# A change to a kernel

A Trainium2 kernel in Tile for eight cores. Each change is traced through the code before it is run; then its result is given, and at the end why.

## The inputs

From the reference program:

~~~python
kernel_name = 'mk_audio_tower_d2_tok_audfeat512_r4_1dc763'
~~~

The reference program's inputs, by name, type and shape, before any split over the cores:

~~~text
x: bfloat16 [64, 256, 64]
L0_tok_weight: bfloat16 [128, 192]
L0_tok_bias: bfloat16 [1, 128]
L0_attn_W_v: bfloat16 [128, 128]
L0_attn_W_theta: bfloat16 [128, 128]
L0_ffn_Wq: bfloat16 [1024, 128]
L0_ffn_bq: bfloat16 [1024]
L0_ffn_keys: bfloat16 [8, 2, 128, 64]
L0_ffn_w_down_embed: bfloat16 [16384, 128]
L0_ffn_w_up_embed: bfloat16 [16384, 128]
L1_attn_Wq: bfloat16 [128, 512]
L1_attn_Wk: bfloat16 [128, 512]
L1_attn_Wv: bfloat16 [128, 512]
L1_attn_Wo: bfloat16 [512, 128]
L1_attn_bo: bfloat16 [128]
L1_ffn_attn_w: bfloat16 [128, 1]
L1_ffn_attn_b: bfloat16 [1]
L1_ffn_gate_w: bfloat16 [128, 8]
L1_ffn_gate_b: bfloat16 [8]
L1_ffn_w1: bfloat16 [8, 128, 512]
L1_ffn_b1: bfloat16 [8, 512]
L1_ffn_w2: bfloat16 [8, 512, 128]
L1_ffn_b2: bfloat16 [8, 128]
~~~

## The kernel

This version passes the check below. Parts that the changes do not touch are left out, as marked.

~~~python
import numpy as np
import ml_dtypes
import concourse.bass as bass
import concourse.tile as tile
from concourse import mybir
BF = mybir.dt.bfloat16
F32 = mybir.dt.float32
I32 = mybir.dt.int32
U32 = mybir.dt.uint32
ALU = mybir.AluOpType
ACTF = mybir.ActivationFunctionType
AX = mybir.AxisListType
PSUM = bass.MemoryType.PSUM
DRAM = bass.MemoryType.DRAM
# ... lines 15 to 20 stand in the diff
    def __init__(self, tc, ins, outs):
        self.tc, self.nc, self.ins, self.outs = tc, tc.nc, ins, outs
    def const(self, arr, dt, name):
        nc = self.nc
        t = self.wp.tile(list(arr.shape), dt, name=name)
        src = nc.inline_tensor(arr, name="c_" + name)
        nc.scalar.dma_start(out=t[:], in_=src[tuple(slice(None) for _ in arr.shape)])
        return t
    def pin(self):
        self.nc.scalar.preload_act_table_set("natural_log_exp_and_others")
    def bankpair(self):
        return self.psX.tile([128, 2, 512], F32, name="px2")
    def bank(self, dt=F32):
        return self.psM.tile([128, 512 if dt == F32 else 1024], dt, name="pm")
    def scratch(self, dt=F32):
        return self.psX.tile([128, 1024 if dt == F32 else 2048], dt, name="px2")
    def bankc(self, dt=F32):
        return self.psC.tile([128, 512 if dt == F32 else 1024], dt, name="pc")
# ... lines 39 to 55 stand in the diff
        nc.vector.tensor_tensor(out=out[:, lo:hi], in0=xc[:, 0:n], in1=rs[:, 0:n], op=ALU.mult)
    def run(self):
        tc, nc, ins = self.tc, self.nc, self.ins
        from contextlib import ExitStack
        with ExitStack() as es:
            P = lambda **k: es.enter_context(tc.tile_pool(**k))
            T = dict(reuse_waits="tile")
            self.wp = P(name="w", bufs=1)
            self.dp = P(name="dram", bufs=1, space=DRAM)
            self.lp = P(name="lnp", bufs=2, **T)
            self.ip = P(name="gidx", bufs=1, **T)
            self.gp = P(name="g", bufs=4, **T)
            self.gt2 = P(name="g2", bufs=2, **T)
            with ExitStack() as ds:
# ... lines 70 to 77 stand in the diff
                    for _ in zip(self.front(0), self.front(1)):
# ... lines 79 to 107 stand in the diff
            if next(c, None) is not None:
                live.append(c)
        self.live = live
        if self.gchunks and self.gpos <= self.clock and not self.live:
            self.start_chunk()
# ... lines 113 to 117 left out
    def flush(self, n):
        while self.gchunks and self.gchunks[0][0] < n:
            self.clock = max(self.clock, self.gpos)
            self.step()
        while self.live:
# ... lines 123 to 155 stand in the diff
        self.identf = self.const(np.eye(128).astype(np.float32), F32, "identf")
        self.wdn, self.wu = [], self.pw.tile([128, 128, 128], BF, name="wu")
        wd = ins["L0_ffn_w_down_embed"].rearrange("(i j) d -> i j d", j=128)
        wu = ins["L0_ffn_w_up_embed"].rearrange("(i j) d -> i j d", j=128)
# ... lines 160 to 166 stand in the diff
        self.iota = self.pw.tile([128, 128, CP], BF, name="iota")
        nc.gpsimd.iota(self.iota[:], [[1, 128], [0, CP]], base=0, channel_multiplier=0, allow_small_or_imprecise_dtypes=True)
    def load_back(self):
        nc, ins, wp = self.nc, self.ins, self.bw
# ... lines 171 to 176 left out
        self.aw = []
        for k in "qkv":
            t = wp.tile([128, 512], BF, name="aw" + k)
# ... lines 180 to 183 left out
        self.wp, keep = wp, self.wp
# ... lines 185 to 189 left out
        self.wp = keep
# ... lines 191 to 203 left out
        pt = self.bank(BF)
# ... lines 205 to 213 left out
        nc.tensor.matmul(pa[:, 128:136], self.ones[0:1, 0:128], self.fgb[:], start=True, stop=True)
        self.gbb = wp.tile([128, 8], F32, name="gbb")
        nc.vector.tensor_copy(out=self.gbb[:], in_=pa[:, 128:136])
        self.xn1 = wp.tile([128, N], BF, name="xn1")
        self.xn2 = wp.tile([128, N], BF, name="xn2")
# ... lines 219 to 227 stand in the diff
        nc.tensor.transpose(pt[:, 256:384], self.wv0[:, 0, :], self.identb[:])
        nc.tensor.transpose(pt[:, 384:512], self.wv0[:, 1, :], self.identb[:])
        nc.vector.tensor_copy(out=self.wt1[:], in_=pt[:, 0:128])
        nc.vector.tensor_copy(out=self.wt2[:], in_=pt[0:64, 128:256])
# ... lines 232 to 242 stand in the diff
        for j in range(4):
# ... lines 244 to 251 stand in the diff
        nc.tensor.matmul(ph[:, 0:HALF], self.wt1[:], s1[:].rearrange("p b n -> p (b n)"), start=True, stop=False)
        nc.tensor.matmul(ph[:, 0:HALF], self.wt2[:], s2[:].rearrange("p b n -> p (b n)"), start=False, stop=False)
        nc.tensor.matmul(ph[:, 0:HALF], self.tb[:], self.ones[0:1, 0:HALF], start=False, stop=True)
        nc.vector.tensor_copy(out=h[:, lo:hi], in_=ph[:, 0:HALF])
# ... lines 256 to 262 stand in the diff
            nc.tensor.matmul(pv[0:S, j // 2, (j % 2) * 256:(j % 2) * 256 + 256], xn[:, b * S:b * S + S], self.wtv[:], start=True, stop=True)
        nc.scalar.copy(tv[:, 0:2, :], pv[0:S, 0, :].rearrange("p (a b) -> p a b", a=2))
        nc.vector.tensor_copy(out=tv[:, 2:4, :], in_=pv[0:S, 1, :].rearrange("p (a b) -> p a b", a=2))
        yield
# ... lines 267 to 273 stand in the diff
            b = hf * 4 + j
            o = po[:, j * S:j * S + S]
            nc.tensor.matmul(o, tv[:, j, 128:256], self.onesS[:], start=True, stop=False)
            nc.tensor.matmul(o, kv[:, j, :], xn[:, b * S:b * S + S], start=False, stop=True)
        nc.vector.tensor_tensor(out=h[:, lo:hi], in0=h[:, lo:hi], in1=po[:, 0:HALF], op=ALU.add)
        yield
        for _ in self.layernorm(h, q, lo, hi):
            yield
# ... lines 282 to 295 stand in the diff
        for g in range(2):
            pm = self.bankpair()
            for j in range(4):
                hh = g * 4 + j
# ... lines 300 to 305 left out
        for g in range(2):
# ... lines 307 to 312 left out
            nc.scalar.copy(bias[:, g * 4:g * 4 + 4, :, :], pm[0:1].rearrange("p c (a b) -> p a c b", a=4))
        self.M, self.bias = M, bias
    def build_tables(self):
        nc = self.nc
        tv = self.table[:, :].rearrange("(i j) (s d) -> i j s d", j=128, s=2)
# ... lines 318 to 333 stand in the diff
        bf = self.bias[:].rearrange("d h c e -> d (h c e)")
        v = sp.tile([128, 8, 2, 8], F32, name="v16")
        for j in range(4):
# ... lines 337 to 355 left out
        for (a0, na, nb, o) in ((0, 1, 8, 0), (1, 1, 4, 8), (2, 2, 2, 12), (4, 4, 1, 16)):
# ... lines 357 to 359 left out
            if na == 1:
                A = lambda t: t.to_broadcast([T, 8, nb])
# ... lines 362 to 380 left out
        code = self.ip.tile([128, 8, 8], I32, name="code%d" % n0)
# ... lines 382 to 384 left out
        self.code = code
    def soft(self, name, n):
        nc = self.nc
        ex = self.ip.tile([128, n, 8, 8], F32, name="ex" + name)
        nc.gpsimd.memset(ex[:], 0.0)
        return ex
    def softmax(self, ex, n):
        nc = self.nc
        nc.scalar.activation(out=ex[:], in_=ex[:], func=ACTF.Exp)
        es = self.sp.tile([128, n, 8], F32, name="es%d" % n)
        nc.vector.tensor_reduce(out=es[:], in_=ex[:], axis=AX.X, op=ALU.add)
        nc.vector.reciprocal(out=es[:], in_=es[:])
        wt = self.sp.tile([128, n, 64], BF, name="wt%d" % n)
        nc.vector.tensor_tensor(out=wt[:].rearrange("p r (h k) -> p r h k", h=8), in0=ex[:], in1=es[:].unsqueeze(3).to_broadcast([128, n, 8, 8]), op=ALU.mult)
        return wt
    def gather_idx(self, n0, T, code):
        nc, sp = self.nc, self.sp
        P = T // 2
        cw = sp.tile([128, 64], F32, name="cw")
        nc.vector.tensor_copy(out=cw[0:T, :].rearrange("p (h k) -> p h k", h=8), in_=code[0:T])
        pt = self.scratch()
        nc.tensor.transpose(pt[0:64, 0:T], cw[0:T, :], self.identf[0:T, 0:T])
        idx = self.ip.tile([128, 64], U32, name="idx%d" % n0)
        pv = pt[0:64, 0:T].rearrange("p (a t) -> p a t", t=2)
        for t in range(2):
            nc.vector.tensor_copy(out=idx[t * 64:t * 64 + 64, 0:P], in_=pv[:, :, t])
        return idx
    def gather_wm(self, n0, T, wt, idx):
        nc, sp = self.nc, self.sp
        P = T // 2
        wm = self.ip.tile([128, 64, 2], BF, name="wm%d" % n0)
        nc.vector.memset(wm[:], 0.0)
        pt = self.scratch(BF)
        nc.tensor.transpose(pt[0:64, 0:T], wt[0:T, :], self.identb[0:T, 0:T])
# ... lines 419 to 430 stand in the diff
        gt = self.gt2.tile([128, CH, 128], BF, name="gt")
        nc.scalar.copy(gt[:, 0:n, :], pg[:, 0:n * 128].rearrange("p (a b) -> p a b", b=128))
        yield 1
        pxo = self.bank()
        px, po = pxo[:, 0:2 * n], pxo[:, 32:32 + 2 * n]
        for j in range(n):
            nc.tensor.matmul(px[:, 2 * j:2 * j + 2], gt[:, j, :], self.q[:, n0 + 2 * j:n0 + 2 * j + 2], start=True, stop=True)
        ge = self.gt2.tile([128, 2 * CH], BF, name="ge")
        if self.in_back:
            x = self.gt2.tile([128, 2 * CH], F32, name="gex")
            u = self.gt2.tile([128, 2 * CH], F32, name="geu")
            x, u = x[:, 0:2 * n], u[:, 0:2 * n]
            nc.vector.tensor_copy(out=x, in_=px)
            nc.vector.tensor_tensor(out=u, in0=x, in1=x, op=ALU.mult)
            nc.vector.tensor_scalar(out=u, in0=u, scalar1=0.044715, scalar2=1.0, op0=ALU.mult, op1=ALU.add)
            nc.vector.tensor_tensor(out=u, in0=u, in1=x, op=ALU.mult)
            nc.scalar.activation(out=u, in_=u, func=ACTF.Exp, scale=-2.0 * float(np.sqrt(2.0 / np.pi)))
            nc.vector.tensor_scalar(out=u, in0=u, scalar1=1.0, scalar2=None, op0=ALU.add)
            nc.vector.reciprocal(out=u, in_=u)
            nc.vector.tensor_tensor(out=ge[:, 0:2 * n], in0=u, in1=x, op=ALU.mult)
        else:
            nc.scalar.activation(out=ge[:, 0:2 * n], in_=px, func=ACTF.Gelu_apprx_tanh)
        yield 1
        V = self.gt2.tile([128, 2 * CH], BF, name="V")
        nc.vector.tensor_tensor(out=V[:, 0:2 * n], in0=ge[:, 0:2 * n], in1=wm[:, c0:c0 + n, :].rearrange("p a t -> p (a t)"), op=ALU.mult)
# ... lines 456 to 463 stand in the diff
        ij = sp.tile([128, 2, 64], I32, name="ij")
        cf = code[0:T].rearrange("p h k -> p (h k)")
        nc.vector.tensor_scalar(out=ij[0:T, 0, :], in0=cf, scalar1=7, scalar2=None, op0=ALU.logical_shift_right)
        nc.vector.tensor_scalar(out=ij[0:T, 1, :], in0=cf, scalar1=127, scalar2=None, op0=ALU.bitwise_and)
        cw = sp.tile([128, 2, 64], BF, name="cwb")
        nc.vector.tensor_copy(out=cw[0:T], in_=ij[0:T])
        pt = self.bank(BF)
        nc.tensor.transpose(pt[:, 0:T], cw[0:T].rearrange("p a b -> p (a b)"), self.identb[0:T, 0:T])
        ijw = self.ip.tile([128, 3, 64], BF, name="ijw%d" % n0)
        for k in range(2):
            pv = pt[k * 64:k * 64 + 64, 0:T].rearrange("p (a t) -> p a t", t=2)
            for t in range(2):
                nc.vector.tensor_copy(out=ijw[t * 64:t * 64 + 64, k, 0:P], in_=pv[:, :, t])
        return ijw
    def dense_w(self, T, wt, ijw):
        nc = self.nc
        P = T // 2
        pt = self.bank(BF)
        nc.tensor.transpose(pt[0:64, 0:T], wt[0:T, :], self.identb[0:T, 0:T])
        pv = pt[0:64, 0:T].rearrange("p (a t) -> p a t", t=2)
        for t in range(2):
            nc.vector.tensor_copy(out=ijw[t * 64:t * 64 + 64, 2, 0:P], in_=pv[:, :, t])
    def dense_x(self, n0, T, gx):
        nc = self.nc
        for j0 in range(0, 128, 8):
            ps = self.bankpair()
            for j in range(8):
                nc.tensor.matmul(ps[:, j // 4, (j % 4) * T:(j % 4 + 1) * T], self.wdT[:, j0 + j, :], self.q[:, n0:n0 + T], start=True, stop=True)
            nc.scalar.activation(out=gx[:, 0:T, j0:j0 + 8].rearrange("p n (a j) -> p a j n", a=2), in_=ps[:, :, 0:4 * T].rearrange("p a (j n) -> p a j n", n=T), func=ACTF.Gelu_apprx_tanh)
            yield 1
# ... lines 494 to 501 stand in the diff
        nc.vector.tensor_tensor(out=A[:, :, 0:cn], in0=io, in1=bc(0), op=ALU.is_equal)
        yield
        nc.vector.tensor_tensor(out=A[:, :, 0:cn], in0=A[:, :, 0:cn], in1=bc(2), op=ALU.mult)
        yield
        nc.vector.tensor_tensor(out=Bm[:, :, 0:cn], in0=io, in1=bc(1), op=ALU.is_equal)
    def g_matmul(self, k, c0, g0, n, AB):
        A, Bm = AB
        pg = self.bankpair()
        for j in range(n):
            for t in range(2):
                pr = slice(t * 64, t * 64 + 64)
                self.nc.tensor.matmul(pg[:, t, j * 128:(j + 1) * 128], A[pr, :, g0 + j], Bm[pr, :, g0 + j], start=True, stop=True)
        return pg
    def g_evac(self, pg, n, direct):
# ... lines 516 to 522 stand in the diff
        r0 = 2 * (c0 + g0)
        gv = self.gx[k][:, r0:r0 + 2 * n, :]
        if direct:
            gv = gv.rearrange("p (j t) e -> p j t e", t=2)
        self.nc.vector.tensor_tensor(out=gv, in0=src, in1=gv, op=ALU.mult)
    def up(self, k):
        nc = self.nc
        n0, T = DT[k]
        po = self.bankc()
        for j in range(128):
# ... lines 533 to 579 stand in the diff
                pass
            AB = {chunks[0]: self.AB}
            groups = []
# ... lines 583 to 590 stand in the diff
                    if oh is not None:
                        for _ in oh:
                            pass
                    oh = None
                    if ci + 1 < len(chunks):
# ... lines 596 to 602 stand in the diff
                prev = (src, k, c0, g0, n, direct)
                last = i + 1 == len(groups) or groups[i + 1][0] != ci
                if last and oh is not None:
                    for _ in oh:
                        pass
                    oh = None
                if i + 1 < len(groups):
                    nx = groups[i + 1]
# ... lines 611 to 633 stand in the diff
            for u in ups:
                for _ in u:
                    pass
# ... lines 637 to 680 stand in the diff
        ls = slice(l0, l0 + S)
        pqv = self.bankpair()
        nc.tensor.matmul(pqv[0:S, 0, :], xs, self.aw[0][:], start=True, stop=True)
        nc.tensor.matmul(pqv[0:S, 1, :], xs, self.aw[2][:], start=True, stop=True)
# ... lines 685 to 696 left out
        pt = self.bank(BF)
# ... lines 698 to 730 left out
        nc.scalar.copy(at[:, :, ls], pa[:, 0:344].rearrange("p (c n) -> p c n", c=4)[:, :, 0:S])
        yield 1
    def gate(self, b0, b1):
        nc, sp = self.nc, self.sp
# ... lines 735 to 742 stand in the diff
        gt = ps[0:S, 0, 128:128 + 8 * nb].rearrange("p (b e) -> p b e", e=8)
        for b in range(nb):
            xb = xn[:, lo + b * S:lo + b * S + S]
# ... lines 746 to 748 left out
        for b in range(nb):
            nc.tensor.matmul(gt[:, b, :], xn[:, lo + b * S:lo + b * S + S], self.fgw[:], start=True, stop=True)
        m = sp.tile([128, 1], F32, name="fm")
        nc.vector.tensor_reduce(out=m[0:PB], in_=a, axis=AX.X, op=ALU.max)
# ... lines 753 to 758 stand in the diff
        pt = self.bank()
# ... lines 760 to 765 stand in the diff
        z = z[:, 0:nb]
        gl = sp.tile([128, 4, 8], F32, name="fgl")
        gl = gl[:, 0:nb]
        bc = lambda ap: ap.to_broadcast([128, nb, 8])
# ... lines 770 to 775 stand in the diff
        ge = sp.tile([128, 4, 8], F32, name="fge")
# ... lines 777 to 793 stand in the diff
        n, nb = hi - lo, b1 - b0
# ... lines 795 to 801 stand in the diff
                hs = slice(lo + b * S, lo + b * S + S)
                nc.vector.scalar_tensor_tensor(out=self.h[:, hs], in0=eo[:, bs], scalar=self.gates[:, b0 + b, e:e + 1], in1=self.h[:, hs], op0=ALU.mult, op1=ALU.add)
        def first(e, c2):
            ps = self.bankpair()
            for a in range(2):
                c = c2 * 2 + a
                nc.tensor.matmul(ps[:, a, 0:n], self.w1[:, e, c * 128:(c + 1) * 128], xs, start=True, stop=True)
            return ps
        units = [(e, c2) for e in range(8) for c2 in range(2)]
# ... lines 811 to 817 stand in the diff
            for a in range(2):
                c = c2 * 2 + a
                nc.scalar.activation(out=ht[:, c, 0:n], in_=ps[:, a, 0:n], func=ACTF.Gelu, bias=self.b12[:, e * 4 + c:e * 4 + c + 1])
            if c2 == 0 and prev is not None:
                finish(*prev)
            if c2 == 1:
                p2 = self.bank()
                for c in range(4):
                    nc.tensor.matmul(p2[:, 0:n], self.w2[:, e * 4 + c, :], ht[:, c, 0:n], start=(c == 0), stop=(c == 3))
                prev = (e, p2)
# ... lines 828 to 834 stand in the diff
        for j in range(f):
            nc.tensor.transpose(pt[0:S, j * 128:(j + 1) * 128], hv[:, j, :], self.identb[:])
        mine = self.bw.tile([128, f * 128], BF, name="mine%d" % b0)
        every = self.bw.tile([128, 8, f * 128], BF, name="every%d" % b0)
# ... lines 839 to 841 left out
        with tc.collective(replica_groups=[list(range(8))], shared_outs=[every[:]], sems=1) as cc:
            (recv,) = cc.sems
            cc.remote_dma_broadcast_einops(every[:], mine[:], remote_sem=recv, repeat="R p f -> S p R f")
# ... lines 845 to 853 stand in the diff
~~~

## The check

Each version is built for the chip and then run in the instruction-level simulator with its race detector on. The run must end, and the outputs must be finite and agree with the reference within bounds. A version can fail by a data race, a semaphore race, a deadlock, NaN or inf, wrong values, a read of memory that it has not written, or a refusal by the build. The simulator fills memory that was never written with NaN and refuses most reads of bytes that still belong to an earlier tile. Tile gives a tile its slot at its first write; tiles of one tag take their slots in the order in which the code first writes them, while other ready work may be reordered; a deadlock over slots is found when the kernel is built.

## Change 1, to the kernel above

~~~diff
--- before.py
+++ after.py
@@ -15,6 +15,14 @@
 B, S, D = 8, 85, 128
 N = B * S
 HALF = 4 * S
+CP, CH = 12, 8
+DT = [(0, 106), (106, 106), (212, 106), (318, 108)]
+GT = [(425, 128), (552, 128)]
+DEND = 425
+GXB = 108 * 128 * 2
+GROUPS = [(0, 5), (5, 8)]
+GMAX = 5 * S
+TX = 108
 def input_shard_spec():
     return {"x": (("core_a", "core_b", "hbm"), None, None)}
 class K:
@@ -39,17 +47,17 @@
     def layernorm(self, h, out, lo, hi):
         nc = self.nc
         n = hi - lo
-        hb = self.lp.tile([128, HALF], BF, name="ln_hb")
+        hb = self.lp.tile([128, GMAX], BF, name="ln_hb")
         nc.scalar.copy(hb[:, 0:n], h[:, lo:hi])
         ps = self.bankpair()
         mp, vp = ps[:, 0, 0:n], ps[:, 1, 0:n]
         nc.tensor.matmul(mp, self.onesd[:], hb[:, 0:n], start=True, stop=True)
-        xc = self.lp.tile([128, HALF], F32, name="ln_xc")
+        xc = self.lp.tile([128, GMAX], F32, name="ln_xc")
         nc.vector.tensor_tensor(out=xc[:, 0:n], in0=h[:, lo:hi], in1=mp, op=ALU.subtract)
         yield
         nc.scalar.activation(out=hb[:, 0:n], in_=xc[:, 0:n], func=ACTF.Square)
         nc.tensor.matmul(vp, self.onesd[:], hb[:, 0:n], start=True, stop=True)
-        rs = self.lp.tile([128, HALF], F32, name="ln_rs")
+        rs = self.lp.tile([128, GMAX], F32, name="ln_rs")
         yield
         nc.scalar.activation(out=rs[:, 0:n], in_=vp, func=ACTF.Ln, bias=self.eps[:])
         nc.scalar.activation(out=rs[:, 0:n], in_=rs[:, 0:n], func=ACTF.Exp, scale=-0.5)
@@ -70,8 +78,9 @@
                 D = lambda **k: ds.enter_context(tc.tile_pool(**k))
                 self.pw = D(name="pw", bufs=1, **T)
                 self.sp = D(name="ps", bufs=2, **T)
-                with (tc.tile_pool(name="fw", bufs=1, **T) as self.fw, tc.tile_pool(name="fs", bufs=2, **T) as self.fs,
-                      tc.tile_pool(name="wdn", bufs=4, **T) as self.wdp, tc.tile_pool(name="il", bufs=3, **T) as self.ilp, ExitStack() as pst):
+                self.ap = D(name="arena", bufs=1, **T)
+                self.fo = 0
+                with ExitStack() as pst:
                     self.psum(pst, "f", 2, 2, 2)
                     self.setup()
                     self.front_weights()
@@ -79,29 +88,22 @@
                         pass
                     self.peer_weights()
                     self.build_tables()
-                self.gxp = D(name="gx", bufs=2, **T)
-                self.op = D(name="oh", bufs=2, **T)
                 with ExitStack() as pst:
                     self.psum(pst, "d", 3, 1, 1)
                     self.dense()
             with tc.tile_pool(name="bw", bufs=1, **T) as self.bw, tc.tile_pool(name="bs", bufs=4, **T) as self.sp, ExitStack() as pst:
-                self.psum(pst, "b", 2, 2, 2)
+                self.psum(pst, "b", 3, 2, 0)
                 self.load_back()
                 with tc.manual_schedule(engines={mybir.EngineType.PE, mybir.EngineType.Activation, mybir.EngineType.DVE}):
-                    (a0, a1), (b0, b1) = GROUPS
-                    self.drive(self.back(a0, a1))
-                    self.flush(N)
-                    for _ in self.experts(a0, a1):
-                        pass
-                    for _ in self.back(b0, b1):
-                        pass
-                    for _ in self.experts(b0, b1):
-                        pass
-    def drive(self, gen):
-        for cost in gen:
-            self.clock += cost
-            if cost:
-                self.step()
+                    self.back()
+    def fa(self, shape, dt, name):
+        size = int(np.prod(shape[1:])) * (2 if dt == BF else 4)
+        t = self.ap.tile(shape, dt, name=name, offset=self.fo)
+        self.fo += (size + 31) // 32 * 32
+        assert self.fo <= GXB
+        return t
+    def at(self, shape, dt, name, off):
+        return self.ap.tile(shape, dt, name=name, offset=off)
     def step(self):
         live = []
         for c in self.live:
@@ -123,33 +125,34 @@
             self.step()
     def psum(self, stack, tag, x, m, c):
         for n, b in (("psX", x), ("psM", m), ("psC", c)):
-            setattr(self, n, stack.enter_context(self.tc.tile_pool(name=n + tag, bufs=b, space=PSUM, reuse_waits="tile")))
+            if b:
+                setattr(self, n, stack.enter_context(self.tc.tile_pool(name=n + tag, bufs=b, space=PSUM, reuse_waits="tile")))
     def setup(self):
         tc, nc, ins, wp = self.tc, self.nc, self.ins, self.wp
         bf = ml_dtypes.bfloat16
         self.pin()
-        self.xt = [self.fw.tile([S, 4, 192], BF, name="xt%d" % k) for k in range(2)]
+        self.xt = [self.fa([S, 4, 192], BF, "xt%d" % k) for k in range(2)]
         for k in (1, 0):
             nc.sync.dma_start(out=self.xt[k][:], in_=ins["x"][4 * k:4 * k + 4, 0:255, :].rearrange("b (n t) d -> n b (t d)", t=3))
-        self.tw = self.fw.tile([128, 192], BF, name="tw")
+        self.tw = self.fa([128, 192], BF, "tw")
         nc.scalar.dma_start(out=self.tw[:], in_=ins["L0_tok_weight"][:, :])
         self.identb = self.const(np.eye(128).astype(bf), BF, "identb")
-        self.wv0 = self.fw.tile([128, 2, 128], BF, name="wv0")
+        self.wv0 = self.fa([128, 2, 128], BF, "wv0")
         nc.scalar.dma_start(out=self.wv0[:, 0, :], in_=ins["L0_attn_W_theta"][:, :])
         nc.scalar.dma_start(out=self.wv0[:, 1, :], in_=ins["L0_attn_W_v"][:, :])
-        self.tb = self.fw.tile([1, 128], BF, name="tb")
+        self.tb = self.fa([1, 128], BF, "tb")
         nc.scalar.dma_start(out=self.tb[:], in_=ins["L0_tok_bias"][:, :])
         self.onesd = wp.tile([128, 128], BF, name="onesd")
         nc.vector.memset(self.onesd[:], 1.0 / 128)
-        self.ones = wp.tile([128, HALF], BF, name="ones")
+        self.ones = wp.tile([128, GMAX], BF, name="ones")
         nc.vector.memset(self.ones[:], 1.0)
         self.eps = wp.tile([128, 1], F32, name="eps")
         nc.vector.memset(self.eps[:], 1e-5)
-        self.keys = self.fw.tile([128, 16, 64], BF, name="keys")
+        self.keys = self.fa([128, 16, 64], BF, "keys")
         nc.sync.dma_start(out=self.keys[:], in_=ins["L0_ffn_keys"].rearrange("h c e f -> e (h c) f"))
-        self.pwq = self.fw.tile([128, 8, 128], BF, name="pwq")
+        self.pwq = self.fa([128, 8, 128], BF, "pwq")
         nc.sync.dma_start(out=self.pwq[:], in_=ins["L0_ffn_Wq"].rearrange("(h p) d -> p h d", p=128))
-        self.pbq = self.fw.tile([8, 128], BF, name="pbq")
+        self.pbq = self.fa([8, 128], BF, "pbq")
         nc.scalar.dma_start(out=self.pbq[:], in_=ins["L0_ffn_bq"].rearrange("(h p) -> h p", p=128))
         self.codes = wp.tile([128, 128], I32, name="codes")
         nc.gpsimd.iota(self.codes[:], [[1, 128]], base=0, channel_multiplier=0)
@@ -160,7 +163,7 @@
         for c in range(8):
             js = slice(c * 16, c * 16 + 16)
             nc.sync.dma_start(out=self.wu[:, js, :], in_=wu[:, js, :])
-            t = self.wdp.tile([128, 16, 128], BF, name="wdn")
+            t = self.at([128, 16, 128], BF, "wdn%d" % c, GXB + 4096 * c)
             nc.sync.dma_start(out=t[:], in_=wd[:, js, :])
             self.wdn.append(t)
         self.table = self.dp.tile([16384, 256], BF, name="table")
@@ -219,9 +222,9 @@
         self.gates = wp.tile([128, 8, 8], F32, name="gates")
     def front_weights(self):
         nc = self.nc
-        self.wt1 = self.fw.tile([128, 128], BF, name="wt1")
-        self.wt2 = self.fw.tile([64, 128], BF, name="wt2")
-        self.wtv = self.fw.tile([128, 256], BF, name="wtv")
+        self.wt1 = self.fa([128, 128], BF, "wt1")
+        self.wt2 = self.fa([64, 128], BF, "wt2")
+        self.wtv = self.fa([128, 256], BF, "wtv")
         pt = self.bank(BF)
         nc.tensor.transpose(pt[:, 0:128], self.tw[:, 0:128], self.identb[:])
         nc.tensor.transpose(pt[0:64, 128:256], self.tw[:, 128:192], self.identb[:])
@@ -232,11 +235,11 @@
         nc.scalar.copy(self.wtv[:], pt[:, 256:512])
         self.h = self.wp.tile([128, N], F32, name="h")
         self.q = self.wp.tile([128, N], BF, name="q")
-        self.xn0 = self.fw.tile([128, N], BF, name="xn0")
-        self.onesS = self.fw.tile([S, S], BF, name="onesS")
+        self.xn0 = self.fa([128, N], BF, "xn0")
+        self.onesS = self.fa([S, S], BF, "onesS")
         nc.vector.memset(self.onesS[:], 1.0 / S)
     def front(self, hf):
-        nc, sp = self.nc, self.fs
+        nc = self.nc
         h, q, xn = self.h, self.q, self.xn0
         lo, hi = hf * HALF, hf * HALF + HALF
         p1, p2 = self.bank(BF), self.bankc(BF)
@@ -244,8 +247,8 @@
             nc.tensor.transpose(p1[:, j * 86:j * 86 + S], self.xt[hf][:, j, 0:128], self.identb[0:S, 0:S])
             nc.tensor.transpose(p2[0:64, j * 86:j * 86 + S], self.xt[hf][:, j, 128:192], self.identb[0:S, 0:S])
         yield
-        s1 = sp.tile([128, 4, S], BF, name="s1")
-        s2 = sp.tile([64, 4, S], BF, name="s2")
+        s1 = self.fa([128, 4, S], BF, "s1%d" % hf)
+        s2 = self.fa([64, 4, S], BF, "s2%d" % hf)
         nc.vector.tensor_copy(out=s1[:], in_=p1[:, 0:344].rearrange("p (b n) -> p b n", b=4)[:, :, 0:S])
         nc.scalar.copy(s2[:], p2[0:64, 0:344].rearrange("p (b n) -> p b n", b=4)[:, :, 0:S])
         ph = self.bank()
@@ -256,7 +259,7 @@
         yield
         for _ in self.layernorm(h, xn, lo, hi):
             yield
-        tv = sp.tile([S, 4, 256], BF, name="tv")
+        tv = self.fa([S, 4, 256], BF, "tv%d" % hf)
         pv = self.bankpair()
         for j in range(4):
             b = hf * 4 + j
@@ -267,7 +270,7 @@
         pk = self.bank()
         for j in range(4):
             nc.tensor.matmul(pk[:, j * 128:j * 128 + 128], tv[:, j, 0:128], tv[:, j, 128:256], start=True, stop=True)
-        kv = sp.tile([128, 4, 128], BF, name="kv")
+        kv = self.fa([128, 4, 128], BF, "kv%d" % hf)
         nc.scalar.mul(kv[:], pk[:].rearrange("p (a b) -> p a b", a=4), 1.0 / (S * float(np.sqrt(128.0))))
         po = self.bankc()
         for j in range(4):
@@ -282,14 +285,14 @@
         yield
     def peer_weights(self):
         nc, wp = self.nc, self.wp
-        kt = self.fw.tile([128, 8, 128], BF, name="kt")
+        kt = self.fa([128, 8, 128], BF, "kt")
         pt = self.bankc(BF)
         for hh in range(8):
             nc.tensor.transpose(pt[:, hh * 128:(hh + 1) * 128], self.keys[:, 2 * hh:2 * hh + 2, :].rearrange("e c f -> e (c f)"), self.identb[:])
         nc.vector.tensor_copy(out=kt[:], in_=pt[:].rearrange("p (a b) -> p a b", a=8))
         pb = self.bank(BF)
         nc.tensor.transpose(pb[:, 0:8], self.pbq[:], self.identb[0:8, 0:8])
-        bq = self.fw.tile([128, 8], BF, name="bqT")
+        bq = self.fa([128, 8], BF, "bqT")
         nc.vector.tensor_copy(out=bq[:], in_=pb[:, 0:8])
         M = self.pw.tile([128, 8, 2, 128], BF, name="M")
         bias = self.pw.tile([1, 8, 2, 128], BF, name="bias")
@@ -318,16 +321,16 @@
         self.wdT = self.pw.tile([128, 128, 128], BF, name="wdT")
         for c in range(8):
             js = slice(c * 16, c * 16 + 16)
-            il = self.ilp.tile([128, 16, 2, 128], BF, name="il")
+            il = self.at([128, 16, 2, 128], BF, "il%d" % (c % 2), GXB + 32768 + 8192 * (c % 2))
             nc.vector.tensor_copy(out=il[:, :, 0, :], in_=self.wdn[c][:])
             nc.vector.tensor_copy(out=il[:, :, 1, :], in_=self.wu[:, js, :])
             nc.gpsimd.dma_start(out=tv[:, js, :, :], in_=il[:])
-            for k in range(2):
-                pt = self.bankc(BF)
-                for j in range(8):
-                    nc.tensor.transpose(pt[:, j * 128:(j + 1) * 128], self.wdn[c][:, k * 8 + j, :], self.identb[:])
-                dst = self.wdT[:, c * 16 + k * 8:c * 16 + k * 8 + 8, :]
-                nc.scalar.copy(dst, pt[:].rearrange("p (a b) -> p a b", b=128))
+    def wdt_unit(self, c):
+        nc = self.nc
+        pt = self.scratch(BF)
+        for j in range(16):
+            nc.tensor.transpose(pt[:, j * 128:(j + 1) * 128], self.wdn[c][:, j, :], self.identb[:])
+        nc.scalar.copy(self.wdT[:, c * 16:c * 16 + 16, :], pt[:].rearrange("p (a b) -> p a b", b=128))
     def route(self, n0, T, ex):
         nc, sp = self.nc, self.sp
         Mf = self.M[:].rearrange("d h c e -> d (h c e)")
@@ -419,12 +422,18 @@
         pv = pt[0:64, 0:T].rearrange("p (a t) -> p a t", t=2)
         for t in range(2):
             nc.vector.tensor_copy(out=wm[t * 64:t * 64 + 64, 0:P, t], in_=pv[:, :, t])
-        return [(n0 + 2 * c0, min(CH, P - c0), idx, wm, c0) for c0 in range(0, P, CH)]
-    def gather_chunk(self, n0, n, idx, wm, c0):
+        skip = 1 if n0 == GT[1][0] else 0
+        return [(n0 + 2 * c0, min(CH, P - c0), idx, wm, c0, skip if c0 == 0 else 0) for c0 in range(0, P, CH)]
+    def gather_chunk(self, n0, n, idx, wm, c0, skip):
         nc = self.nc
         g = self.gp.tile([128, CH, 256], BF, name="g")
         for j in range(n):
-            nc.gpsimd.indirect_dma_start(out=g[:, j, :], out_offset=None, in_=self.table[:, :], in_offset=bass.IndirectOffsetOnAxis(ap=idx[:, c0 + j:c0 + j + 1], axis=0))
+            off = bass.IndirectOffsetOnAxis(ap=idx[:, c0 + j:c0 + j + 1], axis=0)
+            if n0 == GT[0][0]:
+                nc.gpsimd.indirect_dma_start(out=g[:, j, 0:128], out_offset=None, in_=self.ins["L0_ffn_w_down_embed"][:, :], in_offset=off)
+                nc.gpsimd.indirect_dma_start(out=g[:, j, 128:256], out_offset=None, in_=self.ins["L0_ffn_w_up_embed"][:, :], in_offset=off)
+            else:
+                nc.gpsimd.indirect_dma_start(out=g[:, j, :], out_offset=None, in_=self.table[:, :], in_offset=off)
         pg = self.bank(BF)
         for j in range(n):
             nc.tensor.transpose(pg[:, j * 128:(j + 1) * 128], g[:, j, 0:128], self.identb[:])
@@ -456,8 +465,8 @@
         yield 1
         for j in range(n):
             nc.tensor.matmul(po[:, 2 * j:2 * j + 2], g[:, j, 128:256], V[:, 2 * j:2 * j + 2], start=True, stop=True)
-        hv = self.h[:, n0:n0 + 2 * n]
-        nc.vector.tensor_tensor(out=hv, in0=hv, in1=po, op=ALU.add)
+        hv = self.h[:, n0 + skip:n0 + 2 * n]
+        nc.vector.tensor_tensor(out=hv, in0=hv, in1=po[:, skip:], op=ALU.add)
     def dense_ij(self, n0, T, code):
         nc, sp = self.nc, self.sp
         P = T // 2
@@ -494,8 +503,10 @@
     def onehot(self, k, c0):
         nc = self.nc
         cn = min(CP, DT[k][1] // 2 - c0)
-        A = self.op.tile([128, 128, CP], BF, name="ohA")
-        Bm = self.op.tile([128, 128, CP], BF, name="ohB")
+        u = self.nu % 2
+        self.nu += 1
+        A = self.at([128, 128, CP], BF, "ohA%d" % u, 2 * GXB + 3072 * u)
+        Bm = self.at([128, 128, CP], BF, "ohB%d" % u, 2 * GXB + 6144 + 3072 * u)
         bc = lambda m: self.ijw[k][:, m, c0:c0 + cn].unsqueeze(1).to_broadcast([128, 128, cn])
         io = self.iota[:, :, 0:cn]
         self.AB = A, Bm
@@ -516,7 +527,8 @@
         src = pg[:, :, 0:n * 128].rearrange("p t (j e) -> p j t e", e=128)
         if direct:
             return src
-        gs = self.op.tile([128, 8, 128], BF, name="gs")
+        self.ng = (self.ng + 1) % 3
+        gs = self.at([128, 8, 128], BF, "gs%d" % self.ng, 2 * GXB + 12288 + 2048 * self.ng)
         self.nc.scalar.copy(gs[:, 0:2 * n, :].rearrange("p (j t) e -> p j t e", t=2), src)
         return gs[:, 0:2 * n, :]
     def g_apply(self, src, k, c0, g0, n, direct):
@@ -533,47 +545,64 @@
             nc.tensor.matmul(po[:, 0:T], self.wu[:, j, :], self.gx[k][:, 0:T, j], start=(j == 0), stop=(j == 127))
             if j % 8 == 7:
                 yield 1
-        nc.vector.tensor_tensor(out=self.h[:, n0:n0 + T], in0=self.h[:, n0:n0 + T], in1=po[:, 0:T], op=ALU.add)
+        m = min(T, DEND - n0)
+        nc.vector.tensor_tensor(out=self.h[:, n0:n0 + m], in0=self.h[:, n0:n0 + m], in1=po[:, 0:m], op=ALU.add)
     def late_routes(self):
-        ex = self.soft("l", 2)
-        idx = []
-        for m, t in enumerate(GT[1:]):
-            yield from self.route(*t, ex[:, m])
-            idx.append(self.gather_idx(*t, self.code))
+        ex = self.soft("l", 3)
+        yield from self.route(*GT[1], ex[:, 0])
+        idx = self.gather_idx(*GT[1], self.code)
+        yield 1
+        for m in (2, 3):
+            yield from self.route(*DT[m], ex[:, m - 1])
+            self.ijw.append(self.dense_ij(*DT[m], self.code))
             yield 1
-        wt = self.softmax(ex, 2)
-        yield 1
-        for m, t in enumerate(GT[1:]):
-            self.gchunks += self.gather_wm(*t, wt[:, m, :], idx[m])
+        wt = self.softmax(ex, 3)
+        yield 1
+        self.gchunks += self.gather_wm(*GT[1], wt[:, 0, :], idx)
+        yield 1
+        for m in (2, 3):
+            self.dense_w(DT[m][1], wt[:, m - 1, :], self.ijw[m])
             yield 1
     def dense(self):
         nc, tc = self.nc, self.tc
+        E = mybir.EngineType
         self.in_back = False
         self.gchunks, self.live = [], []
-        self.clock, self.gpos = 0.0, 0.0
-        self.gx = gx = [self.gxp.tile([128, 114, 128], BF, name="gx") for _ in DT[:2]]
-        xg = [self.dense_x(*DT[k], gx[k]) for k in range(2)]
-        def xs(k, n):
-            for _ in range(n):
-                next(xg[k], None)
-        ex = self.soft("e", 4)
-        for _ in self.route(*GT[0], ex[:, 3]):
-            pass
-        idx = self.gather_idx(*GT[0], self.code)
+        self.clock = self.gpos = 0.0
+        self.nu = self.ng = 0
+        ex = self.soft("e", 3)
         ijw = self.ijw = []
-        for k, t in enumerate(DT):
-            for _ in self.route(*t, ex[:, k]):
-                xs(0, 1)
-            ijw.append(self.dense_ij(*t, self.code))
-        wt = self.softmax(ex, 4)
-        self.dense_w(DT[0][1], wt[:, 0, :], ijw[0])
-        self.gchunks += self.gather_wm(*GT[0], wt[:, 3, :], idx)
-        for k in (1, 2):
-            self.dense_w(DT[k][1], wt[:, k, :], ijw[k])
-        xs(0, 16)
-        xs(1, 16)
+        gx = self.gx = [None] * 4
+        gx[0] = gx[2] = self.at([128, TX, 128], BF, "gx0", 0)
+        xg = self.dense_x(*DT[0], gx[0])
+        def xunits():
+            for c in range(8):
+                self.wdt_unit(c)
+                yield
+                if c:
+                    for _ in range(2):
+                        next(xg)
+                        yield
+        xu = xunits()
+        with tc.manual_schedule(engines={E.PE}):
+            for _ in self.route(*GT[0], ex[:, 2]):
+                pass
+            idx = self.gather_idx(*GT[0], self.code)
+            for k in range(2):
+                for _ in self.route(*DT[k], ex[:, k]):
+                    next(xu, None)
+                    next(xu, None)
+                ijw.append(self.dense_ij(*DT[k], self.code))
+            for _ in xu:
+                pass
+            wt = self.softmax(ex, 3)
+            for k in range(2):
+                self.dense_w(DT[k][1], wt[:, k, :], ijw[k])
+            self.gchunks += self.gather_wm(*GT[0], wt[:, 2, :], idx)
+            for _ in xg:
+                pass
+        gx[1] = gx[3] = self.at([128, TX, 128], BF, "gx1", GXB)
         late = self.late_routes()
-        E = mybir.EngineType
         with tc.manual_schedule(engines={E.PE, E.Activation, E.DVE}):
             chunks = [(k, c0) for k, t in enumerate(DT) for c0 in range(0, t[1] // 2, CP)]
             for _ in self.onehot(*chunks[0]):
@@ -583,8 +612,9 @@
             for ci, (k, c0) in enumerate(chunks):
                 cn = min(CP, DT[k][1] // 2 - c0)
                 groups += [(ci, k, c0, g0, min(4, cn - g0)) for g0 in range(0, cn, 4)]
-            oh, ohk = None, None
-            ups, x2, prev = [], None, None
+            per = [sum(1 for g in groups if g[1] == k) for k in range(len(DT))]
+            oh, ohk, prev = None, None, None
+            ups, x2, done, pos = [], self.dense_x(*DT[1], gx[1]), 0, 0
             pg = self.g_matmul(*groups[0][1:], AB[chunks[0]])
             for i, (ci, k, c0, g0, n) in enumerate(groups):
                 if g0 == 0:
@@ -596,7 +626,7 @@
                         oh, ohk = self.onehot(*chunks[ci + 1]), chunks[ci + 1]
                         next(oh)
                         AB[ohk] = self.AB
-                direct = x2 is not None and i % 3 == 2
+                direct = late is None and x2 is not None and i % 3 == 2
                 src = self.g_evac(pg, n, direct)
                 if prev is not None:
                     self.g_apply(*prev)
@@ -611,23 +641,24 @@
                     pg = self.g_matmul(*nx[1:], AB[chunks[nx[0]]])
                 if oh is not None:
                     next(oh, None)
-                for _ in range(2 if i % 15 == 14 else 1):
+                pos += 1
+                while done < 16 and done < (16 * pos + per[k] - 1) // per[k]:
+                    done += 1
                     if ups and next(ups[0], None) is None:
                         ups.pop(0)
                     if x2 is not None:
                         next(x2, None)
                 if i + 1 == len(groups) or groups[i + 1][1] != k:
                     self.g_apply(*prev)
-                    prev = None
+                    prev, done, pos = None, 0, 0
                     for u in ups:
                         for _ in u:
                             pass
                     ups = [self.up(k)]
-                    x2 = None
-                    if k == 0:
-                        gx.append(gx[0])
-                        x2 = self.dense_x(*DT[2], gx[0])
-                if next(late, None) is not None:
+                    x2 = self.dense_x(*DT[k + 2], gx[k + 2]) if k + 2 < len(DT) else None
+                if late is not None:
+                    if next(late, None) is None:
+                        late = None
                     self.clock += 1.0
                 self.clock += 1.75
                 self.step()
@@ -637,44 +668,74 @@
             while self.live:
                 self.live = [c for c in self.live if next(c, None) is not None]
         self.in_back = True
-    def back(self, b0, b1):
+    def back(self):
+        (a0, a1), (b0, b1) = GROUPS
+        self.pin()
+        eka, ata = self.attn_bufs(0)
+        ekb, atb = self.attn_bufs(1)
+        for _ in self.attn_pre(a0, a1, eka):
+            self.clock += 1.2
+            self.step()
+        todo = [(b, a0, eka, ata) for b in range(a0, a1)]
+        live, side, tick, stage = [], [], 0, 0
+        while True:
+            if tick % 2 == 0 and todo:
+                b, g0, ek, at = todo.pop(0)
+                live.append([0, b, self.attn_seq(b * S, (b - g0) * S, ek, at)])
+            for e in sorted(live, key=lambda e: (1, 4, 6, 7, 2, 3, 5, 0).index(e[0])):
+                next(e[2])
+                e[0] += 1
+            live = [e for e in live if e[0] < 8]
+            side = [g for g in side if next(g, None) is not None]
+            tick += 1
+            self.clock += 1.3
+            self.step()
+            if stage == 0 and not todo:
+                self.flush(N)
+                side.append(self.attn_pre(b0, b1, ekb))
+                stage = 1
+            elif stage == 1 and not side and not live:
+                todo = [(b, b0, ekb, atb) for b in range(b0, b1)]
+                side.append(self.attn_post(a0, a1, ata))
+                stage = 2
+            elif stage == 2 and not todo and not live and not side:
+                break
+        for _ in self.attn_post(b0, b1, atb):
+            pass
+        for g0, g1 in GROUPS:
+            for _ in self.experts(g0, g1):
+                pass
+    def attn_bufs(self, k):
+        return [self.bw.tile([128, 4, GMAX], BF, name="%s%d" % (n, k)) for n in ("ek", "at")]
+    def attn_pre(self, b0, b1, ek):
         nc = self.nc
         lo, hi = b0 * S, b1 * S
-        n, nb = hi - lo, b1 - b0
-        xn = self.xn1
-        self.pin()
-        for _ in self.layernorm(self.h, xn, lo, hi):
+        n = hi - lo
+        for _ in self.layernorm(self.h, self.xn1, lo, hi):
             pass
-        yield 3.0
-        ek = self.sp.tile([128, 4, HALF], BF, name="ek")
-        at = self.sp.tile([128, 4, HALF], BF, name="at")
+        yield 1
         for c2 in range(2):
             pk = self.bankpair()
             for a in range(2):
                 c = 2 * c2 + a
-                nc.tensor.matmul(pk[:, a, 0:n], self.aw[1][:, c * 128:(c + 1) * 128], xn[:, lo:hi], start=True, stop=True)
+                nc.tensor.matmul(pk[:, a, 0:n], self.aw[1][:, c * 128:(c + 1) * 128], self.xn1[:, lo:hi], start=True, stop=True)
             nc.scalar.activation(out=ek[:, 2 * c2:2 * c2 + 2, 0:n], in_=pk[:, :, 0:n], func=ACTF.Exp)
-        todo = list(range(b0, b1))
-        live = []
-        tick = 0
-        while todo or live:
-            if tick % 2 == 0 and todo:
-                c = todo.pop(0)
-                live.append([0, self.attn_seq(c * S, c * S - lo, ek, at)])
-            for e in sorted(live, key=lambda e: (1, 4, 6, 7, 2, 3, 5, 0).index(e[0])):
-                next(e[1])
-                e[0] += 1
-            live = [e for e in live if e[0] < 8]
-            tick += 1
-            yield 1.3
-        po = self.bankc()
+            yield 1
+    def attn_post(self, b0, b1, at):
+        nc = self.nc
+        lo, hi = b0 * S, b1 * S
+        n = hi - lo
+        po = self.bank()
         for c in range(4):
             nc.tensor.matmul(po[:, 0:n], self.awo[:, c, :], at[:, c, 0:n], start=(c == 0), stop=False)
         nc.tensor.matmul(po[:, 0:n], self.abo[:], self.ones[0:1, 0:n], start=False, stop=True)
         nc.vector.tensor_tensor(out=self.h[:, lo:hi], in0=po[:, 0:n], in1=self.h[:, lo:hi], op=ALU.add)
-        yield 1.0
-        self.gate(b0, b1)
-        yield 8.0
+        yield 1
+        for _ in self.layernorm(self.h, self.xn2, lo, hi):
+            pass
+        yield 1
+        for g0 in range(b0, b1, 3):
+            yield from self.gate(g0, min(g0 + 3, b1))
     def attn_seq(self, c0, l0, ek, at):
         nc, sp = self.nc, self.sp
         xs = self.xn1[:, c0:c0 + S]
@@ -735,8 +796,6 @@
         lo, hi = b0 * S, b1 * S
         n, nb = hi - lo, b1 - b0
         xn = self.xn2
-        for _ in self.layernorm(self.h, xn, lo, hi):
-            pass
         PB = 32 * nb
         ps = self.bankpair()
         a, lg = ps[0:PB, 0, 0:S], ps[:, 1, 0:9 * nb].rearrange("p (b e) -> p b e", e=9)
@@ -753,6 +812,7 @@
         nc.vector.tensor_scalar(out=m[0:PB], in0=m[0:PB], scalar1=-1.0, scalar2=None, op0=ALU.mult)
         ea = sp.tile([128, S], F32, name="fea")
         nc.scalar.activation(out=ea[0:PB], in_=a, func=ACTF.Exp, bias=m[0:PB])
+        yield 1
         gs = sp.tile([S, 4, 9], F32, name="gsm")
         nc.vector.memset(gs[:], 1.0)
         nc.vector.tensor_copy(out=gs[:, 0:nb, 0:8], in_=gt)
@@ -760,6 +820,7 @@
         nc.tensor.transpose(pt[0:S, 0:PB], ea[0:PB], self.identf[0:PB, 0:PB])
         aT = sp.tile([S, 4, 128], F32, name="faT")
         nc.vector.tensor_copy(out=aT[:, 0:nb], in_=pt[0:S, 0:PB].rearrange("p (b k) -> p b k", k=32)[:, :, 0:1].to_broadcast([S, nb, 128]))
+        yield 1
         for b in range(nb):
             nc.tensor.matmul(lg[:, b, :], aT[:, b, :], gs[:, b, :], start=True, stop=True)
         z = sp.tile([128, 4], F32, name="fz")
@@ -770,6 +831,7 @@
         nc.vector.reciprocal(out=z.unsqueeze(2), in_=lg[:, :, 8:9])
         nc.vector.tensor_tensor(out=gl, in0=lg[:, :, 0:8], in1=bc(z.unsqueeze(2)), op=ALU.mult)
         nc.vector.tensor_tensor(out=gl, in0=gl, in1=self.gbb[:].unsqueeze(1).to_broadcast([128, nb, 8]), op=ALU.add)
+        yield 1
         t8 = sp.tile([128, 4, 8], F32, name="t8")
         for b in range(nb):
             nc.vector.max(out=t8[:, b, :], in_=gl[:, b, :])
@@ -777,17 +839,20 @@
         ge = ge[:, 0:nb]
         nc.vector.tensor_tensor(out=ge, in0=gl, in1=bc(t8[:, 0:nb, 0:1]), op=ALU.subtract)
         nc.scalar.activation(out=ge, in_=ge, func=ACTF.Exp)
+        yield 1
         mk = sp.tile([128, 4, 8], F32, name="mk")
         mk = mk[:, 0:nb]
         nc.vector.tensor_tensor(out=mk, in0=gl, in1=bc(t8[:, 0:nb, 1:2]), op=ALU.is_ge)
         nc.vector.tensor_tensor(out=mk, in0=ge, in1=mk, op=ALU.mult)
         nc.vector.tensor_reduce(out=z, in_=ge, axis=AX.X, op=ALU.add)
+        yield 1
         z2 = sp.tile([128, 4], F32, name="fz2")
         z2 = z2[:, 0:nb]
         nc.vector.tensor_reduce(out=z2, in_=mk, axis=AX.X, op=ALU.add)
         nc.vector.scalar_tensor_tensor(out=z, in0=z, scalar=1e-9, in1=z2, op0=ALU.mult, op1=ALU.add)
         nc.vector.reciprocal(out=z, in_=z)
         nc.vector.tensor_tensor(out=self.gates[:, b0:b1, :], in0=mk, in1=bc(z.unsqueeze(2)), op=ALU.mult)
+        yield 1
     def experts(self, b0, b1):
         nc, sp = self.nc, self.sp
         lo, hi = b0 * S, b1 * S
@@ -795,7 +860,7 @@
         xs = self.xn2[:, lo:hi]
         prev = None
         def finish(e, p2):
-            eo = sp.tile([128, HALF], F32, name="eo")
+            eo = sp.tile([128, GMAX], F32, name="eo")
             nc.scalar.activation(out=eo[:, 0:n], in_=p2[:, 0:n], func=ACTF.Gelu, bias=self.b12[:, 32 + e:33 + e])
             for b in range(nb):
                 bs = slice(b * S, b * S + S)
@@ -811,7 +876,7 @@
         pend = first(*units[0])
         for u, (e, c2) in enumerate(units):
             if c2 == 0:
-                ht = sp.tile([128, 4, HALF], BF, name="ht")
+                ht = sp.tile([128, 4, GMAX], BF, name="ht")
             ps = pend
             if u + 1 < 16:
                 pend = first(*units[u + 1])
@@ -828,7 +893,7 @@
                 yield
         finish(*prev)
         f = n // S
-        hb = sp.tile([128, HALF], BF, name="hb")
+        hb = sp.tile([128, GMAX], BF, name="hb")
         nc.vector.tensor_copy(out=hb[:, 0:n], in_=self.h[:, lo:hi])
         pt = self.bank(BF)
         hv = hb[:, 0:n].rearrange("d (p f) -> d f p", f=f)
@@ -845,9 +910,5 @@
             cc.wait_inc(recv, 16, acquire=[every[:]])
         ov = self.outs[0].rearrange("(r b) n d -> r (b n d)", r=8)[:, lo * 128:hi * 128].rearrange("r (p f) -> p r f", p=S)
         nc.sync.dma_start(out=ov, in_=every[0:S])
-CP, CH = 12, 8
-DT = [(0, 114), (114, 114), (228, 112)]
-GT = [(340, 114), (454, 114), (568, 112)]
-GROUPS = [(0, 4), (4, 8)]
 def kernel(tc, ins, outs):
     K(tc, ins, outs).run()
~~~

### Trace

1. Hunks in order.
- Constants: DT becomes (0,106),(106,106),(212,106),(318,108). GT becomes (425,128),(552,128). GXB=108*128*2=27648 and GMAX=425.
- layernorm tiles widen to 425.
- Pools fw, fs, wdn, il, gx and oh become one arena with byte offsets. The back PSUM split becomes 3/2/0.
- The wdT transposes move into `wdt_unit`, in a psX scratch. The first gather chunk reads the embed tables directly, and a `skip` column appears.
- Onehot and gs buffers sit at arena offsets. `up` is clipped at DEND.
- `late_routes` now routes GT[1], DT[2] and DT[3], with `dense_ij` and `dense_w`. The `dense` loop is repaced.
- Attention is split into pre, seq and post; `gate` becomes a generator.

2. Does the token cover stay exact? DT[3] routes 318..425, and `m = min(T, DEND - n0)` is 107, so h gets 318..424. GT[0] covers 425..552. GT[1] covers 552..679, and `skip` is 1 on its first chunk, so `po[:, skip:]` adds 553 onward. Each of 680 tokens is added once. Both slices have 2n-skip columns.

3. Does the arena fit its own map? The `fa` bytes are xt 3072, tw 384, wv0 512, tb 256, keys 2048, pwq 2048, pbq 256, wt1/wt2/wtv 1024, xn0 1376, onesS 192, s1/s2 2816, tv 4096, kv 2048, kt 2048 and bqT 32. They sum to 22208, under the asserted 27648. wdn ends at 27648+32768=60416, where il0 starts; il1 ends at 76800. Onehots take 55296..67584, and gs ends at 73728. Tiles of different phases overlap, but each later first write follows the earlier tiles' last accesses in code: `for _ in xu` finishes the wdn readers before gx1 is written.

4. Does wdT exist before `dense_x` reads it? Unit c fills columns 16c..16c+15. After c=1 blocks 0 and 1 run (columns 0..15); after c=7 blocks 12 and 13. Then `for _ in xg` runs 14 and 15. Fourteen calls of `next(xg)` meet sixteen yields, so no StopIteration escapes.

5. gx[2] is gx[0]: does `dense_x` overwrite what `up(0)` still needs? Per pacing step `next(ups[0], None)` issues matmuls j..j+7, then `next(x2, None)` writes the same block. For P=53 the chunks are 12,12,12,12,5, giving 3+3+3+3+2=14 groups; at pos=14, (224+13)//14=16, so all sixteen blocks are written before the next k. The order is up then x2, so the new values land after the reads.

6. Onehot buffers: `u = self.nu % 2` alternates per chunk. Chunk ci+1 takes the buffer of ci-1, whose last g_matmul was issued before ci's first group. The order closes this.

7. psX in the dense loop has three slots. The holders are a direct pg, the next pg and an x2 pair. `direct = late is None and ...` keeps late scratch out of that peak. Three suffice.

8. psM in the dense loop has one slot: `self.psum(pst, "d", 3, 1, 1)`. Who uses `bank()` there? `gather_chunk` allocates `pxo = self.bank()` and writes px in its second segment. It then crosses two yields (after ge, after V) before the po matmuls and the add into h release it. The old late code used only `gather_idx` and `gather_wm`, which take `self.scratch()`, from psX. The new late code calls `self.dense_ij(*DT[m], self.code)` and `self.dense_w(...)`, and both say `pt = self.bank(BF)`, tag pm.

9. Can they fall inside a chunk's open interval? Each iteration ends with `next(late, None)`, then `self.step()`. The first chunk can start at i=0, since gpos=0. If `start_chunk` does not advance the generator, segments run at steps s+1..s+4, and pxo is open when late runs at s+3 and s+4. If it does advance it, that is s+2 and s+3. `start_chunk` is left out, so the spacing is not known. The clock rises 2.75 per iteration, and a new chunk waits only for gpos and for the old one to end. Eight chunks of eight rows come from GT[0].

10. With R yields per route, the calls fall at late steps 2R+2, 3R+3, 3R+6 and 3R+7, so at i=2R+1, 3R+2, 3R+5 and 3R+6. For R=5 these are 11, 17, 20 and 21. With chunks every four iterations and no priming, the open values are i=3,4,7,8,11,12, and 11 is hit. For R=6, i=20 is hit. With R=4 at that spacing (9,14,17,18) none is hit. R is left out, so one miss is possible, but four calls, two of them adjacent, face a slot held for two gaps of a short cycle.

11. What follows from a hit? PE is under `manual_schedule`, so its order is code order. The `dense_ij` transpose writes a new pm tile and needs the only slot. That slot is freed after the chunk's po matmul and add, and that matmul sits later on PE. The transpose waits for a matmul behind it, a cycle over slots.

12. Is column 2 of ijw[2] written in time? Chunk 10's onehot begins at i=26 and reads `bc(2)` on its second advance, in the same iteration. `dense_w` for m=2 runs at i=3R+5, which is in time for R up to 6. R is unseen; 22 xunits advanced two at a time over two routes fit R of 5 or 6.

13. The back phase: psX 3 pairs and psM 2 make eight banks, and no printed back line calls `bankc`. attn_pre, attn_post and experts use widths of 425 fp32 columns, 1700 bytes, inside the 2 KiB bank that the Trainium skill's PSUM page gives per matmul. `gate` has at most three batches, PB=96. Its pair is held over yields, against a third psX slot. The hidden attn_seq lines limit a full count.

14. The gather operands: the first chunk writes two 128-column halves of g from the embed tables, and GpSimd issues the indirect DMAs, as the skill's DMA page requires. Later chunks have n0 of 441 and up and use table, holding the same rows, so values agree.

15. Weighing: the arena, token cover and gx reuse close on printed lines. The open fault is the single psM slot shared by a suspended gather chunk and the late `dense_ij`/`dense_w`. It would be met at the build, before values matter. It depends on the hidden pacing, so a pass stays possible. The forecast is a slot deadlock.

Verdict before the run: it deadlocks (chance of passing: 39 in 100).

### Result

The version deadlocked.

~~~text
concourse.bass_interp.DeadlockException: Deadlock detected!
Tile g_2789 (needed by I-2792, InstDMACopy from kernel.py::436) is waiting for a slot of tag 'g' (without tag= or offset=, a tile's tag is its name) of pool 'g' (bufs=4); all of that tag's slots are held by g_2089, g_2306, g_2473, g_2620.
Tile pm_2233 (needed by I-2234, InstMatmult from kernel.py::480) is waiting for a slot of tag 'pm' (without tag= or offset=, a tile's tag is its name) of pool 'psMd' (bufs=1); all of that tag's slots are held by pm_2170.
If the tiles on a line above must be live at the same time, raise bufs= for their tag or give some of them another tag.
Core 0, ins I-2236, InstTensorCopy from kernel.py::485 deadlocked waiting for instruction I-2234, InstMatmult from kernel.py::480 to complete in instruction I-2236
Core 0, ins I-2237, InstTensorCopy from kernel.py::485 deadlocked waiting for instruction I-2234, InstMatmult from kernel.py::480 to complete in instruction I-2237
Core 0, ins I-2237, InstTensorCopy from kernel.py::485 deadlocked waiting for instruction I-2236, InstTensorCopy from kernel.py::485 to start in instruction I-2237
Core 0, ins I-2238, InstTensorCopy from kernel.py::485 deadlocked waiting for instruction I-2236, InstTensorCopy from kernel.py::485 to start in instruction I-2238
Core 0, ins I-2239, InstTensorCopy from kernel.py::485 deadlocked waiting 
~~~

## Trying a fix

Steps 8 to 11 found this fault. Tile pm_2233 for I-2234, the `dense_ij` transpose, waits in `psMd` (bufs=1) behind pm_2170, likely a suspended chunk's `pxo`; g_2789 waits in consequence. Both dense helpers need psX scratch, since 3, 1 and 1 already fill eight banks.

~~~diff
--- before.py
+++ after.py
@@ -477,5 +477,5 @@
         cw = sp.tile([128, 2, 64], BF, name="cwb")
         nc.vector.tensor_copy(out=cw[0:T], in_=ij[0:T])
-        pt = self.bank(BF)
+        pt = self.scratch(BF)
         nc.tensor.transpose(pt[:, 0:T], cw[0:T].rearrange("p a b -> p (a b)"), self.identb[0:T, 0:T])
         ijw = self.ip.tile([128, 3, 64], BF, name="ijw%d" % n0)
@@ -488,5 +488,5 @@
         nc = self.nc
         P = T // 2
-        pt = self.bank(BF)
+        pt = self.scratch(BF)
         nc.tensor.transpose(pt[0:64, 0:T], wt[0:T, :], self.identb[0:T, 0:T])
         pv = pt[0:64, 0:T].rearrange("p (a t) -> p a t", t=2)
~~~

Each helper writes its scratch and copies it out without a yield, so its slot frees without any later PE work. While late work runs, `direct` is false, and the next `pg` takes one of three psX slots. The bank total stays eight. Left-out `route` lines could hold a pair, and the back phase with its longer-lived `gate` pair was never reached. Those hidden counts are the remaining risk, but a pass is likely. Chance of passing: 80 in 100.

The patched version passed the check.

The run confirms that scratch in both dense helpers removes the slot cycle and that the check finds no second fault; the patched version was not run on a chip. It cures the fault. Every `dense_ij` and `dense_w` call, the early ones too, now competes for psX's three two-bank slots. No part of change 1 is given up. The `dense_w` hunk was not run alone, so it is not proven needed.

## Why change 1 failed

The deciding rule is in the check's text and the message: a tile that finds every slot of its tag held waits until one is released. If the release needs an instruction that stands behind the waiting one on an engine kept in code order, as PE is here under `manual_schedule`, it never comes. Before change 1 `dense_ij` and `dense_w` ran ahead of the group loop, where no `self.step()` had started a chunk, so nothing suspended could hold tag `pm` against them.

On a chip. The build stops while the instructions are being ordered, so no program exists and nothing reaches a chip.

The trace in hindsight. The forecast was right. Step 8 decided it, by setting pxo's life over two yields against `pt = self.bank(BF)` in the new late calls; step 11 closed the cycle on PE order.

One phrase in step 8 is too wide: "used only `gather_idx` and `gather_wm`". The old `late_routes` also ran `route`, `soft` and `softmax`, and the rest of `route` is left out, so its PSUM use is unseen. Step 9's "Eight chunks of eight rows" is loose: each chunk takes eight columns of `idx`, and each column gathers one table row into each of the 128 partitions. The count of eight chunks stands.

Steps 9, 10 and 12 rested on left-out lines: `start_chunk` and the yield count R. The first run settles that a collision occurs, at a `dense_ij` transpose. It does not give R or say which of the two late `dense_ij` calls it was. The patched version passed, but `dense_w` was not tested alone.

To carry over. When a change moves a helper into a loop that also steps a suspended generator, list the PSUM tags both take. Where the suspended work can hold every slot of a tag and an engine is kept in code order, check that the instruction freeing a slot does not stand behind the helper's first write on that engine.
